# A change to a kernel

A Trainium2 kernel in Tile for eight cores. Each change is traced through the code before it is run; then its result is given, and at the end why.

## The reference

~~~python
import numpy as np
import jax
import jax.numpy as jnp
def _softmax(x, axis=-1):
    return jax.nn.softmax(x, axis=axis)
def _gelu(x):
    return jax.nn.gelu(x, approximate=True)
def _silu(x):
    return jax.nn.silu(x)
def _sigmoid(x):
    return jax.nn.sigmoid(x)
def _layernorm(x, axis=-1, eps=1e-05):
    m = jnp.mean(x, axis=axis, keepdims=True)
    v = jnp.var(x, axis=axis, keepdims=True)
    return (x - m) / jnp.sqrt(v + eps)
def _scatter_add(tgt, idx, src, axis=0):
    return tgt.at[idx].add(src)
def _segment_sum(src, seg, n):
    return jax.ops.segment_sum(src, seg, n)
kernel_name = 'mk_rec_standalone_d1_rec_r8_c248be'
def setup_float32(seed: int=0):
    np.random.seed(seed)
    _w = jnp.asarray
    def _rec_inputs():
        import jax
        import jax.numpy as jnp
        _rk = jax.random.key(0)
        r_feature = -0.0002422 + 0.999987 * jax.random.normal(jax.random.fold_in(_rk, 1), (512, 200, 64), jnp.float32)
        return r_feature
    r_feature = _rec_inputs()
    def _L0_rec_setup():
        import jax, jax.numpy as jnp
        import numpy as np
        B, F, E = (256, 200, 64)
        key = jax.random.key(0)
        k1, k2 = jax.random.split(key)
        feature = jax.random.normal(k1, (B, F, E), dtype=jnp.float32)
        weight = 0.01 * jax.random.normal(k2, (F, E, E), dtype=jnp.float32)
        return {'feature': feature, 'weight': weight}
    _L0_rec_all = _L0_rec_setup()
    _L0_rec_in = {k: v for k, v in _L0_rec_all.items() if k in ('weight',)}
    del _L0_rec_all
    return {'r_feature': r_feature, 'L0_rec_weight': _L0_rec_in['weight']}
def reference_float32(r_feature, L0_rec_weight):
    import jax
    import jax.numpy as jnp
    def _L0_rec_ref(feature, weight):
        import jax, jax.numpy as jnp
        import numpy as np
        B, F, E = (256, 200, 64)
        bilinear = jnp.einsum('bie,ied->bid', feature, weight)
        out = jnp.einsum('bid,bjd->bij', bilinear, feature)
        return out
    y = _L0_rec_ref(r_feature, L0_rec_weight)
    return y
_drawn_inputs = setup_float32
def setup_float32(seed=0):
    import zlib
    import numpy as np
    out = dict(_drawn_inputs(seed))
    spreads = {}
    factors = {}
    for name, (base, spread) in spreads.items():
        noise = np.random.default_rng([zlib.crc32(name.encode()), seed]).standard_normal(out[name].shape)
        drawn = base * np.exp(spread * noise) if base else spread * noise
        out[name] = jnp.asarray(drawn.astype(out[name].dtype))
    for name, factor in factors.items():
        out[name] = (out[name] * factor).astype(out[name].dtype)
    return out
def setup_inputs():
    return {k: jnp.asarray(v).astype(jnp.bfloat16) for k, v in setup_float32(0).items()}
def reference(**inputs):
    out = reference_float32(**{k: v.astype(jnp.float32) for k, v in inputs.items()})
    return jax.tree.map(lambda v: v.astype(jnp.bfloat16), out)
~~~

## The kernel

This version passes the check below.

~~~python
from concourse import mybir
import concourse.bass as bass
from concourse.masks import make_identity
BF = mybir.dt.bfloat16
F32 = mybir.dt.float32
I, E = 200, 64
GB = 32
U = 4
def input_shard_spec():
    return {}
def kernel(tc, ins, outs):
    nc = tc.nc
    f, w = ins["r_feature"], ins["L0_rec_weight"]
    out = outs[0]
    ng = 512 // GB
    with (
        tc.sbuf_pool(name="const", bufs=1) as cpool,
        tc.sbuf_pool(name="work", bufs=2) as pool,
        tc.sbuf_pool(name="stage", bufs=4) as spool,
        tc.psum_pool(name="pst", bufs=2) as pst,
        tc.psum_pool(name="psb", bufs=2) as psb,
        tc.psum_pool(name="psg", bufs=2) as psg,
    ):
        ident = cpool.tile([128, 128], BF, name="ident")
        make_identity(nc, ident[:])
        w2 = cpool.tile([128, 100, E], BF, name="w2")
        wv = w[:, :, :].rearrange("(i t) e d -> t e i d", t=2)
        for t in range(2):
            nc.sync.dma_start(out=w2[64 * t:64 * t + 64], in_=wv[t])
        eng = [nc.vector.tensor_copy, nc.scalar.copy]
        cnt = [0]
        def evac(o, i):
            eng[cnt[0] % 2](o, i)
            cnt[0] += 1
        for g in range(ng):
            fn = pool.tile([128, 50, E], BF, name="fn")
            nc.sync.dma_start(
                out=fn[:], in_=f[GB * g:GB * g + GB].rearrange("b (q r) e -> (b q) r e", q=4))
            ft = pool.tile([128, GB, 4, 25], BF, name="ft")
            for c in range(0, 25, 5):
                pt = pst.tile([128, 5, 128], BF, name="pt")
                for k in range(5):
                    nc.tensor.transpose(pt[:, k], fn[:, 2 * (c + k):2 * (c + k) + 2].rearrange("p t e -> p (t e)"), ident[:])
                evac(ft[:, :, :, c:c + 5], pt[:].rearrange("m k (b q) -> m b q k", q=4))
            ftf = ft[:].rearrange("m b q r -> m b (q r)")
            bt = pool.tile([128, GB, 2, 100], BF, name="bt")
            for c in range(0, 100, 16):
                n = min(16, 100 - c)
                pbs = [psb.tile([128, 16, GB], F32, name=f"pb{t}") for t in range(2)]
                for k in range(n):
                    for t in range(2):
                        s = slice(64 * t, 64 * t + 64)
                        for m in range(2):
                            nc.tensor.matmul(pbs[t][64 * m:64 * m + 64, k], lhsT=w2[s, c + k], rhs=ftf[s, :, c + k], start=True, stop=True)
                for t in range(2):
                    evac(bt[:, :, t, c:c + n], pbs[t][:, :n].rearrange("m p b -> m b p"))
            for u in range(0, GB, U):
                st = spool.tile([128, U, 2, 200], BF, name="st")
                for h in range(0, U, 2):
                    for t in range(2):
                        pg = psg.tile([128, 2, 2, 100], F32, name="pg")
                        s = slice(64 * t, 64 * t + 64)
                        for k in range(2):
                            b = u + h + k
                            for r in range(2):
                                nc.tensor.matmul(pg[:100, k, r], lhsT=bt[s, b, r], rhs=ftf[s, b], start=True, stop=True)
                        evac(st[:100, h:h + 2].rearrange("p b r (j t) -> p b r j t", t=2)[:, :, :, :, t], pg[:100])
                b0 = GB * g + u
                ov = out[b0:b0 + U].rearrange("b (p r) j -> p b (r j)", r=2)
                sv = st[:].rearrange("p b r j -> p b (r j)")
                nc.sync.dma_start(out=ov[:96], in_=sv[:96])
                nc.sync.dma_start(out=ov[96:], in_=sv[96:100])
~~~

## The check

Each version is built for the chip and then run in the instruction-level simulator with its race detector on. The run must end, and the outputs must be finite and agree with the reference within bounds. A version can fail by a data race, a semaphore race, a deadlock, NaN or inf, wrong values, a read of memory that it has not written, or a refusal by the build. The simulator fills memory that was never written with NaN and refuses most reads of bytes that still belong to an earlier tile. Tile gives a tile its slot at its first write; tiles of one tag take their slots in the order in which the code first writes them, while other ready work may be reordered; a deadlock over slots is found when the kernel is built.

## Change 1, to the kernel above

~~~diff
--- before.py
+++ after.py
@@ -1,72 +1,120 @@
 from concourse import mybir
-import concourse.bass as bass
+from concourse.libnrt import ArmIdentity, PhysicalAddress, get_dma_mask_from_physical
 from concourse.masks import make_identity
 BF = mybir.dt.bfloat16
 F32 = mybir.dt.float32
-I, E = 200, 64
+E = 64
+NB = 64
 GB = 32
 U = 4
+NU = NB // U
+S = 3
+NODE = 128
 def input_shard_spec():
-    return {}
+    return {"r_feature": (("core_a", "core_b", "hbm"), None, None)}
 def kernel(tc, ins, outs):
     nc = tc.nc
     f, w = ins["r_feature"], ins["L0_rec_weight"]
     out = outs[0]
-    ng = 512 // GB
+    phys_of = {ArmIdentity(k, n=NODE).logical: ArmIdentity(k, n=NODE).pa.phys for k in range(NODE)}
     with (
         tc.sbuf_pool(name="const", bufs=1) as cpool,
         tc.sbuf_pool(name="work", bufs=2) as pool,
-        tc.sbuf_pool(name="stage", bufs=4) as spool,
         tc.psum_pool(name="pst", bufs=2) as pst,
         tc.psum_pool(name="psb", bufs=2) as psb,
         tc.psum_pool(name="psg", bufs=2) as psg,
     ):
+        st = [cpool.tile([128, U, 2, 200], BF, name=f"st{k}") for k in range(NU)]
+        rcv = [[cpool.tile([128, U, 400], BF, name=f"rcv{r}_{s}") for s in range(S)] for r in range(7)]
+        fn = []
+        for g in range(2):
+            t = cpool.tile([128, 50, E], BF, name=f"fn{g}")
+            fn.append(t)
+        w2 = [cpool.tile([128, 25, E], BF, name=f"w2_{c}") for c in range(4)]
+        wv = w[:, :, :].rearrange("(c i t) e d -> c t e i d", t=2, c=4)
+        def load_f(g):
+            nc.sync.dma_start(
+                out=fn[g][:], in_=f[GB * g:GB * g + GB].rearrange("b (q r) e -> (b q) r e", q=4))
+        load_f(0)
+        for c in range(4):
+            for t in range(2):
+                nc.sync.dma_start(out=w2[c][64 * t:64 * t + 64], in_=wv[c, t])
+        load_f(1)
         ident = cpool.tile([128, 128], BF, name="ident")
         make_identity(nc, ident[:])
-        w2 = cpool.tile([128, 100, E], BF, name="w2")
-        wv = w[:, :, :].rearrange("(i t) e d -> t e i d", t=2)
-        for t in range(2):
-            nc.sync.dma_start(out=w2[64 * t:64 * t + 64], in_=wv[t])
         eng = [nc.vector.tensor_copy, nc.scalar.copy]
         cnt = [0]
         def evac(o, i):
             eng[cnt[0] % 2](o, i)
             cnt[0] += 1
-        for g in range(ng):
-            fn = pool.tile([128, 50, E], BF, name="fn")
-            nc.sync.dma_start(
-                out=fn[:], in_=f[GB * g:GB * g + GB].rearrange("b (q r) e -> (b q) r e", q=4))
+        for g in range(2):
             ft = pool.tile([128, GB, 4, 25], BF, name="ft")
             for c in range(0, 25, 5):
                 pt = pst.tile([128, 5, 128], BF, name="pt")
                 for k in range(5):
-                    nc.tensor.transpose(pt[:, k], fn[:, 2 * (c + k):2 * (c + k) + 2].rearrange("p t e -> p (t e)"), ident[:])
+                    src = fn[g][:, 2 * (c + k):2 * (c + k) + 2].rearrange("p t e -> p (t e)")
+                    nc.tensor.transpose(pt[:, k], src, ident[:])
                 evac(ft[:, :, :, c:c + 5], pt[:].rearrange("m k (b q) -> m b q k", q=4))
             ftf = ft[:].rearrange("m b q r -> m b (q r)")
             bt = pool.tile([128, GB, 2, 100], BF, name="bt")
-            for c in range(0, 100, 16):
-                n = min(16, 100 - c)
-                pbs = [psb.tile([128, 16, GB], F32, name=f"pb{t}") for t in range(2)]
-                for k in range(n):
+            for c in range(4):
+                for lo, n in ((0, 13), (13, 12)):
+                    pbs = [psb.tile([128, 13, GB], F32, name=f"pb{t}") for t in range(2)]
+                    for k in range(n):
+                        for t in range(2):
+                            s = slice(64 * t, 64 * t + 64)
+                            for m in range(2):
+                                nc.tensor.matmul(pbs[t][64 * m:64 * m + 64, k], lhsT=w2[c][s, lo + k],
+                                                 rhs=ftf[s, :, 25 * c + lo + k], start=True, stop=True)
                     for t in range(2):
-                        s = slice(64 * t, 64 * t + 64)
-                        for m in range(2):
-                            nc.tensor.matmul(pbs[t][64 * m:64 * m + 64, k], lhsT=w2[s, c + k], rhs=ftf[s, :, c + k], start=True, stop=True)
-                for t in range(2):
-                    evac(bt[:, :, t, c:c + n], pbs[t][:, :n].rearrange("m p b -> m b p"))
-            for u in range(0, GB, U):
-                st = spool.tile([128, U, 2, 200], BF, name="st")
+                        evac(bt[:, :, t, 25 * c + lo:25 * c + lo + n], pbs[t][:, :n].rearrange("m p b -> m b p"))
+            for u in range(GB // U):
+                sv = st[g * (GB // U) + u]
                 for h in range(0, U, 2):
                     for t in range(2):
                         pg = psg.tile([128, 2, 2, 100], F32, name="pg")
                         s = slice(64 * t, 64 * t + 64)
                         for k in range(2):
-                            b = u + h + k
+                            b = u * U + h + k
                             for r in range(2):
                                 nc.tensor.matmul(pg[:100, k, r], lhsT=bt[s, b, r], rhs=ftf[s, b], start=True, stop=True)
-                        evac(st[:100, h:h + 2].rearrange("p b r (j t) -> p b r j t", t=2)[:, :, :, :, t], pg[:100])
-                b0 = GB * g + u
-                ov = out[b0:b0 + U].rearrange("b (p r) j -> p b (r j)", r=2)
-                sv = st[:].rearrange("p b r j -> p b (r j)")
-                nc.sync.dma_start(out=ov[:96], in_=sv[:96])
-                nc.sync.dma_start(out=ov[96:], in_=sv[96:100])
+                        evac(sv[:100, h:h + 2].rearrange("p b r (j t) -> p b r j t", t=2)[:, :, :, :, t], pg[:100])
+        def store(b0, src):
+            ov = out[b0:b0 + U].rearrange("b (p r) j -> p b (r j)", r=2)
+            nc.sync.dma_start(out=ov[:96], in_=src[:96])
+            nc.sync.dma_start(out=ov[96:], in_=src[96:100])
+        mine = [t[:].rearrange("p b r j -> p b (r j)") for t in st]
+        shared = [t[:] for row in rcv for t in row]
+        with tc.collective(replica_groups=[list(range(8))], shared_outs=shared, sems=7 * S + 1) as cc:
+            credit = cc.sems[7 * S]
+            for arm in tc.SwitchCoreId([mybir.EngineType.Pool, mybir.EngineType.SP], n=NODE):
+                rank = arm.logical % 8
+                base = arm.logical - rank
+                if rank == 0:
+                    cc.wait_entry_barrier(synchronizes=[])
+                    for k in range(NU // 2):
+                        store(U * k, mine[k])
+                    for k in range(NU):
+                        for r in range(7):
+                            slot = rcv[r][k % S]
+                            src = phys_of[base + 1 + r]
+                            m = bin(get_dma_mask_from_physical(src, arm.pa.phys)).count("1")
+                            cc.wait_inc(cc.sems[r * S + k % S], m, acquire=[slot[:]])
+                            store(NB * (r + 1) + U * k, slot[:])
+                            if k + S < NU:
+                                pa = PhysicalAddress.from_phys(src)
+                                back = get_dma_mask_from_physical(arm.pa.phys, src)
+                                cc.remote_sem_update(credit, pid=pa.pnc, routing_id=pa.rid,
+                                                     dma_engine_mask=back & -back, release=[slot[:]])
+                        if k < NU // 2:
+                            store(U * (NU // 2 + k), mine[NU // 2 + k])
+                else:
+                    dst = phys_of[base]
+                    pa = PhysicalAddress.from_phys(dst)
+                    for k in range(NU):
+                        slot = rcv[rank - 1][k % S]
+                        if k >= S:
+                            cc.wait_inc(credit, 1, acquire_for_writing=[slot[:]], block_collective=True)
+                        cc.remote_dma(slot[:100], mine[k][:100], remote_sem=cc.sems[(rank - 1) * S + k % S],
+                                      pid=pa.pnc, routing_id=pa.rid,
+                                      dma_engine_mask=get_dma_mask_from_physical(arm.pa.phys, dst))
~~~

### Trace

**Step 1. Hunks in order.**
- Imports and constants: `NB = 64`, `NU = 16`, `S = 3`, `NODE = 128`.
- `input_shard_spec` splits dim 0 of `r_feature` over three axes, so each of eight cores should see 64 batches.
- `phys_of` maps logical to physical ids.
- The `stage` pool goes. `cpool` now holds sixteen `st`, twenty-one `rcv`, two `fn`, four `w2` chunks.
- Loads are reordered: `load_f(0)`, eight weight loads, `load_f(1)`.
- The group loop runs twice. `pb` shrinks from 16 to 13 columns with `(0,13),(13,12)` pieces.
- `pg` results go to `st[g * 8 + u]`.
- A collective with 22 semaphores sends results of ranks 1 to 7 into rank 0's `rcv`; rank 0 stores everything.

**Step 2. Space.** An `st` tile is 4·2·200·2 = 3200 B; sixteen make 51200. `rcv` is 21·3200 = 67200. `fn` is 2·6400 = 12800, `w2` is 4·3200 = 12800, `ident` 256. `work` holds `ft` 2·6400 and `bt` 2·12800, together 38400. The sum is 182656 B, about 178.4 KiB, well below the roughly 208 KiB the Trainium skill's page "SBUF — State Buffer" gives as usable. PSUM: `pt` 1280 B, two banks; `pb0` and `pb1` 13·32·4 = 1664 B, four banks; `pg` 1600 B, two banks. Eight of eight.

**Step 3. Does the split weight still index the right field?** `"(c i t) e d -> c t e i d"` gives field 50c + 2i + t. The matmul uses `w2[c][s, lo + k]` with `ftf[s, :, 25 * c + lo + k]`. First: c=0, lo+k=0, pair 0. Middle: c=2, lo=13, k=0: fields 126+t, pair 63 = 25·2+13. Last: c=3, lo=13, k=11: pair 99, fields 198+t. The `ftf` column q·25+r comes from `fn` partition (b q), rows 2r+t, field 50q+2r+t, which is the same pair number. The evacuation to `25 * c + lo` covers 0–12, 13–24, and so on to 99. No `bt` column is left unwritten.

**Step 4. PSUM accesses.** Row half t writes only `pbs[t]`, and `pg` is one tile per t, so the two row tiles never write one tile. Each matmul has `start=True` and is never added to later, so a cleared bit elsewhere in the bank does no damage. `pg[:100]` is written for both k and both r before the evacuation. The reader takes exactly `[:, :n]`; the 13th column of a 12-wide piece is not read.

**Step 5. Local results.** `sv = st[g * (GB // U) + u]`: g=0,u=0 gives 0; g=0,u=7 gives 7; g=1,u=7 gives 15. The batch is `u * U + h + k`, at most 31, inside `bt`. Only partitions 0–99 are written; `store` reads 0–95 and 96–99, and `remote_dma` sends `[:100]`. No NaN rows leave. The `st` tiles have separate names and are written once, so a sender's source is not overwritten while in flight.

**Step 6. Does rank 0 cover the output?** First loop: `store(U * k, mine[k])`, k 0–7, batches 0–31. The tail `U * (8 + k)` covers 32–63. For r=0,k=0 the row is 64; r=6,k=15 gives 448+60 = 508 to 511. Source `phys_of[base + 1 + r]` is rank r+1, matching `rcv[rank - 1]`. The shard order must equal logical order; the axis definition is not printed, and neither is how outputs of ranks that store nothing are treated.

**Step 7. Can a data wait be met by the wrong increment?** Sender rank 1: k=0,1,2 use semaphores 0,1,2. At k=3 it needs a credit before touching semaphore 0 again. Rank 0 waits m on `cc.sems[r * S + k % S]`, where m is the popcount of the src-to-rank-0 mask; the sender passes the same mask from `arm.pa.phys` to `dst`. The Trainium skill's DMA page warns that two DMAs in flight sharing a semaphore can satisfy an early wait. Here transfer k+3 follows the credit, which follows wait k, so one transfer per semaphore is in flight. How a 100-partition remote transfer is spread over the mask is not printed.

**Step 8. Slot reuse.** Is `rcv[0][0]` overwritten while its store still reads? The update carries `release=[slot[:]]`, after `store(...)`, both halves of which read the slot. The sender has `acquire_for_writing=[slot[:]]` before `remote_dma`. The two ends pair up, and the next read is behind the next `wait_inc` with `acquire=[slot[:]]`.

**Step 9. The shared credit semaphore.** All credits for one sender land on `credit`; up to three may be outstanding. Can credit k=1 arrive ahead of credit k=0 and meet the wait at k=3? `back & -back` keeps one bit, so every credit to that sender runs on the same DMA engine and adds 1. They are issued in the order k=0, k=1, k=2. Issue order alone would prove nothing, but the DMA page says a semaphore increment is a strongly ordered write, landing after every earlier write of that engine. Credit 0 therefore lands first. Even an early second credit only raises the count, and each wait asks for one more. Whether the detector models this order is the open part.

**Step 10. Counts.** Credits are sent for `k + S < NU`, k 0–12: thirteen. The sender waits for k 3–15: thirteen. Data: sixteen sends, sixteen waits per sender. Nothing is left over.

**Step 11. Can it stall?** Rank 0 first waits at the entry barrier, then stores eight local tiles, then at k=0 visits r=0..6. Each sender sends k=0,1,2 without credit. At k=0 rank 0 returns credits for k=3; at k=12 for k=15; k=13–15 need none. Rank 0 never waits for a transfer whose credit it has not already issued in an earlier trip, so no cycle appears. Senders print no `wait_entry_barrier`; whether `remote_dma` carries the barrier is not shown. The `rcv` tiles have no earlier local user, and `shared_outs=shared` hands all of them to the collective, so an early arrival finds no other tile's data there by the printed code.

**Step 12. Operands.** `fn[g]` is loaded by `load_f(g)` before its transposes read it; `ident` is made before use. Sources and destinations of the new DMAs are SBUF or DRAM, never PSUM. `store` keeps the 96 and 4 split, with contiguous 400-element rows.

**Step 13. Weighing.** Arithmetic, space and counts all close. The riskiest new access is the remote write into `rcv[rank - 1][k % S]` at k ≥ 3, closed by `cc.wait_inc(credit, 1, acquire_for_writing=[slot[:]], ...)` against `release=[slot[:]]`. Next is the ordering of credits, closed by `dma_engine_mask=back & -back`. A semaphore race on `credit` is the first alternative, should that order not be recognised. The forecast is that the version passes.

Verdict before the run: it passes the check (chance of passing: 73 in 100).

### Result

The version failed with a semaphore race.

~~~text
concourse.bass_interp.WorkerRaceCondition: Worker process crashed during simulation: 2 (exit code 1), 3 (exit code 1), 4 (exit code 1), 5 (exit code 1), 6 (exit code 1), 7 (exit code 1), 8 (exit code 1)
Worker 2 raised bass_rust.SemaphoreRace: core 0 (I-1659) increments semaphore 122:collective_21_88 from 1 to 2 and is ordered neither after Pool (I-17870)'s wait for it >= 1 nor after core 0 (I-1629) (incremented it to 1), which that wait counted: on hardware it may land first and be what that wait saw instead.
(The other workers' errors are in this exception's `raised`, and on stderr.)
~~~

## Trying a fix

The message names worker 2's semaphore 122, `collective_21_88`; with S = 3, index 21 is `cc.sems[7 * S]`, the line `credit = cc.sems[7 * S]`. Rank 0's I-1629 raised it to 1 and I-1659 to 2, likely the credits of k = 0 and k = 1; Pool I-17870 waits for 1, likely before the send of k = 3. The first three sends need no credit, so rank 0 may issue credit 1 before that wait passes. `back & -back` keeps one engine, but for the checker a write after an earlier write in one ring is not ordered, so step 9's argument fails. Credit 1 could stand for credit 0 while `rcv[r][0]` is still read. A credit semaphore per slot is needed: the next credit on it follows data k + S, which the sender sends only after its wait.

~~~diff
--- before.py
+++ after.py
@@ -86,6 +86,6 @@
         mine = [t[:].rearrange("p b r j -> p b (r j)") for t in st]
         shared = [t[:] for row in rcv for t in row]
-        with tc.collective(replica_groups=[list(range(8))], shared_outs=shared, sems=7 * S + 1) as cc:
-            credit = cc.sems[7 * S]
+        with tc.collective(replica_groups=[list(range(8))], shared_outs=shared, sems=8 * S) as cc:
+            credit = [cc.sems[7 * S + s] for s in range(S)]
             for arm in tc.SwitchCoreId([mybir.EngineType.Pool, mybir.EngineType.SP], n=NODE):
                 rank = arm.logical % 8
@@ -105,5 +105,5 @@
                                 pa = PhysicalAddress.from_phys(src)
                                 back = get_dma_mask_from_physical(arm.pa.phys, src)
-                                cc.remote_sem_update(credit, pid=pa.pnc, routing_id=pa.rid,
+                                cc.remote_sem_update(credit[k % S], pid=pa.pnc, routing_id=pa.rid,
                                                      dma_engine_mask=back & -back, release=[slot[:]])
                         if k < NU // 2:
@@ -115,5 +115,5 @@
                         slot = rcv[rank - 1][k % S]
                         if k >= S:
-                            cc.wait_inc(credit, 1, acquire_for_writing=[slot[:]], block_collective=True)
+                            cc.wait_inc(credit[k % S], 1, acquire_for_writing=[slot[:]], block_collective=True)
                         cc.remote_dma(slot[:100], mine[k][:100], remote_sem=cc.sems[(rank - 1) * S + k % S],
                                       pid=pa.pnc, routing_id=pa.rid,
~~~

Credit k and the wait at k + 3 use the same residue, and credit k + 3 comes only after the data sent behind that wait, so each increment is ordered. Residue 0 carries five credits and five waits, residues 1 and 2 four each. The collective takes 24 semaphores instead of 22, and SBUF is unchanged. The remaining risk is a later fault, in the stores or the joining of arms, that the early stop hid. Chance of passing: 85 in 100.

The patched version passed the check.

The run confirms that a credit semaphore per slot removes the reported race and that no further fault was hidden; the patched version was not run on a chip. It cures the unordered increments, giving up no overlap, only two more semaphores. "Credit 1 could stand for credit 0 while `rcv[r][0]` is still read" is too strong: issued in loop order, credit 1 follows the wait for slot 0's store. Its k numbers are inferred.

## Why change 1 failed

The rule is the message's: an increment must come after the wait it could falsely meet, or after the increments which that wait counted. Credit k=1 depends on transfer 1, not on the wait at k=3, and one shared ring orders no write after an earlier write for the checker. Before the change all slots were local and Tile made every semaphore, so no credit was needed.

The message says the increment "may land first". The Trainium skill's DMA page disagrees for one engine: an increment is a strongly ordered write, and `back & -back` keeps a single engine. That rests on the two updates being issued in loop order (not run).

On a chip the credits should therefore land in order, and only the checker objects.

The trace in hindsight. Step 9 found the place: "up to three may be outstanding", and asked whether credit k=1 could meet the wait at k=3. It then closed it with the strongly ordered write and with "Even an early second credit only raises the count". The second claim misses that a count does not tell which slot was freed; it is harmless only if credit k=1 is issued after credit k=0, whose `release=[slot[:]]` has by then waited for slot 0's store. The first argues about the chip, while the check needs the increment ordered after the wait or after the increments which that wait counted; the step itself left that open.

Step 7 argued one data transfer in flight per semaphore, which holds only if the wait before transfer k+3 counts credit k or a credit issued after it, so it rests on the issue order in step 9. The same question put to `credit` answers differently, since `if k >= S` lets three transfers go before any wait.

Step 13 takes the ordering of credits as closed by the mask, which the check does not accept, and the race it named as first alternative is what came. The sums in steps 2 and 10 recount correctly.

To carry over. Where a change returns credits to a sender that may run several slots ahead, check that each increment of a credit semaphore is ordered after every wait that does not count it, or after the increments which that wait counted. Here, with one semaphore for S free slots, it was ordered after neither, and the checker rejected it although all credits to one sender use one DMA engine.
